# A change to a kernel

A Trainium2 kernel in raw Bass. Each change is traced through the code before it is run; then its result is given, and at the end why.

## The inputs

From the reference program:

~~~python
kernel_name = 'mk_decoder_postln_d2_seqx_r4_184c0b'
~~~

The reference program's inputs, by name, type and shape:

~~~text
x: float32 [1, 2048, 256]
ctx_768: float32 [1, 1601, 192]
L0_attn_conv_w: float32 [256, 1, 3, 3]
L0_attn_pe_w: float32 [256, 256]
L0_attn_qkv_w: float32 [768, 256]
L0_attn_out_w: float32 [256, 256]
L0_xattn_w_q: float32 [256, 1024]
L0_xattn_w_k: float32 [192, 1024]
L0_xattn_w_v: float32 [192, 1024]
L0_xattn_w_out: float32 [1024, 256]
L0_xattn_b_out: float32 [256]
L0_ffn_norm_weight: float32 [256]
L0_ffn_router_weight: float32 [16, 256]
L0_ffn_router_bias: float32 [16]
L0_ffn_fc1_weight: float32 [16, 1024, 256]
L0_ffn_fc1_bias: float32 [16, 1024]
L0_ffn_fc2_weight: float32 [16, 256, 1024]
L0_ffn_fc2_bias: float32 [16, 256]
L1_attn_wq: float32 [256, 2, 128]
L1_attn_wk: float32 [256, 2, 128]
L1_attn_wv: float32 [256, 2, 128]
L1_attn_wo: float32 [2, 128, 256]
L1_xattn_w_q: float32 [256, 256]
L1_xattn_b_q: float32 [256]
L1_xattn_w_k: float32 [192, 256]
L1_xattn_b_k: float32 [256]
L1_xattn_w_v: float32 [192, 256]
L1_xattn_b_v: float32 [256]
L1_xattn_w_o: float32 [256, 256]
L1_xattn_b_o: float32 [256]
L1_ffn_routing_token: float32 [256]
L1_ffn_gamma_light: float32 [256]
L1_ffn_w1_light: float32 [256, 128]
L1_ffn_b1_light: float32 [128]
L1_ffn_w2_light: float32 [128, 256]
L1_ffn_b2_light: float32 [256]
L1_ffn_gamma_heavy: float32 [256]
L1_ffn_w1_heavy: float32 [256, 1024]
L1_ffn_b1_heavy: float32 [1024]
L1_ffn_w2_heavy: float32 [1024, 256]
L1_ffn_b2_heavy: float32 [256]
~~~

## The kernel

This version passes the check below. Parts that the changes do not touch are left out, as marked.

~~~python
import concourse.bass as bass
import numpy as np
from concourse import mybir
from contextlib import ExitStack
F32 = mybir.dt.float32
BF16 = mybir.dt.bfloat16
F32R = mybir.dt.float32r
U32 = mybir.dt.uint32
ALU = mybir.AluOpType
ACT = mybir.ActivationFunctionType
AX = mybir.AxisListType
P = 128
T = 2048
D = 256
NT = T // P
DJ = D // P
# ... lines 17 to 19 left out
NC_ = (CTX + P - 1) // P
LAST = CTX - (NC_ - 1) * P
QG = 512
LN_EPS = 1e-5
BIG = 1e30
class Seq:
    def __init__(self, eng, sem):
        self.eng, self.sem, self.n = eng, sem, 0
    def __call__(self, ins):
        self.n += 1
        ins.then_inc(self.sem, 1)
        self.eng.wait_ge(self.sem, self.n)
FIRST = 64
def ge(eng, sem, value):
    eng.wait_ge(sem, value + FIRST)
# ... lines 35 to 40 left out
class Mem:
    def __init__(self, nc, ctx, sems):
        self.nc, self.ctx, self.sems = nc, ctx, sems
    def sb(self, name, shape, dt=F32):
        return self.ctx.enter_context(self.nc.sbuf_tensor(name, shape, dt))
    def ps(self, name, shape, dt=F32):
        return self.ctx.enter_context(self.nc.psum_tensor(name, shape, dt))
    def sem(self, name):
        self.sems.append(self.nc.alloc_semaphore(name=name))
        return self.sems[-1]
def l0_attention_heads(nc, A, G, sems):
    H, HD = 16, 16
    with ExitStack() as ctx:
        m = Mem(nc, ctx, sems)
        o_nat = G.o_nat
        qT = m.sb("qT", [P, 16, T], BF16)
        kT = m.sb("kT", [P, 8, T], BF16)
        v1 = m.sb("v1", [P, NT, 16, HD + 1], BF16)
        qp = m.sb("qp", [P, DJ, T], BF16)
# ... lines 60 to 69 stand in the diff
                    a, spot = c % 8 // 4, 4 * (c // 8) + c % 4
                    queue.dma_start(kT[64 * a:64 * a + HD, spot, cols], kp[mine, c // 8, cols]).then_inc(sem, 16)
        first, rest = slice(0, 512), slice(512, T)
        with ExitStack() as c1:
            m1 = Mem(nc, c1, sems)
            xp = m1.sb("xp", [P, DJ, T + 2])
# ... lines 76 to 102 stand in the diff
            with nc.Block() as block:
                @block.sync
                def _(sp):
                    x_in = A["xT"].rearrange("(j p) t -> p j t", p=P)
                    sp.dma_start(xp[:, :, 1:515], x_in[:, :, 0:514]).then_inc(s_in, 16)
                    sp.dma_start(cw[:, :, :], A["conv"].rearrange("(j p) k -> p j k", p=P)).then_inc(s_cw, 16)
# ... lines 109 to 119 stand in the diff
                    nc.gpsimd.memset(xp[:, :, T + 1:T + 2], 0.0).then_inc(s_edge, 1)
                    nc.gpsimd.memset(v1[:, :, :, HD:HD + 1], 1.0).then_inc(s_one, 1)
                    for c in range(16):
                        nc.gpsimd.memset(qT[:, c, :].bitcast(F32), 0.0).then_inc(s_zero, 1)
                    for c in range(8):
                        nc.gpsimd.memset(kT[:, c, :].bitcast(F32), 0.0).then_inc(s_zero, 1)
                    identities(nc, pool, G, s_set)
                @block.vector
# ... lines 128 to 139 stand in the diff
                                ins.then_inc(s_tap if i == 1 else s_conv, 1)
                    def embed(n):
                        dve.wait_ge(s_conv, 2 * n + 2)
                        for j in range(DJ):
                            dve.wait_ge(s_full, place["xs", n, j] + 1)
                            nc.vector.tensor_tensor(xs[:, j, n * 512:(n + 1) * 512], bank(("xs", n, j))[:, :],
                                                    xc[:, j, n * 512:(n + 1) * 512], ALU.add).then_inc(s_xs, 1)
                    def keys(n):
                        for j in range(DJ):
                            dve.wait_ge(s_full, place["k", n, j] + 1)
                            nc.vector.tensor_copy(kp[:, j, n * 512:(n + 1) * 512],
                                                  bank(("k", n, j))[:, :]).then_inc(s_k, 1)
                    dve.wait_ge(s_edge, 2)
                    dve.wait_ge(s_cw, 16)
                    dve.wait_ge(s_in, 16)
                    conv(0)
                    dve.wait_ge(s_in2, 16)
                    conv(1)
                    embed(0)
                    conv(2)
                    embed(1)
                    conv(3)
                    keys(0)
                    embed(2)
                    keys(1)
# ... lines 165 to 175 stand in the diff
                    for unit in order:
                        x, n, j = unit
                        wait_bank(pe_, unit)
                        if x == "xs":
                            pe_.wait_ge(s_conv, 2 * n + 2)
                        else:
                            pe_.wait_ge(s_xs, 2 * n + 2 if x != "v" else 8)
                        for k in range(DJ):
                            if x == "v":
                                mm = nc.tensor.matmul(bank(unit)[:, 0:D], xs[:, k, n * P:(n + 1) * P],
                                                      wqkv[:, k, 2 * D:3 * D], start=(k == 0), stop=(k == 1))
                                continue
                            w0 = j * P + (D if x == "k" else 0)
                            w = pe[:, k, w0:w0 + P] if x == "xs" else wqkv[:, k, w0:w0 + P]
                            src = xc if x == "xs" else xs
                            mm = nc.tensor.matmul(bank(unit)[:, :], w, src[:, k, n * 512:(n + 1) * 512],
                                                  start=(k == 0), stop=(k == 1))
# ... lines 193 to 208 stand in the diff
            NU = 4
            rows = [m2.sb(f"rows{i}", [P, T], BF16) for i in range(NU)]
            prT = [m2.sb(f"prT{i}", [P, 16, P], BF16) for i in range(NU)]
            mx = [m2.sb(f"mx{i}", [P, 2], BF16) for i in range(NU)]
            mb = [m2.sb(f"mb{i}", [P, 1]) for i in range(NU)]
            sb_ = [m2.sb(f"sums{i}", [P, 2], BF16) for i in range(2)]
# ... lines 215 to 221 stand in the diff
            def run(eng, step):
                for n in range(2 * NU):
                    step(n, n % NU)
                with eng.Fori(2, NS // NU - 1) as b:
                    for u in range(NU):
                        step(b * NU + u, u)
                for n in range(NS - NU, NS):
                    step(n, n % NU)
            with nc.Block() as block:
                @block.sync
                def _(sp):
                    sp.wait_ge(s_q, 8)
# ... lines 234 to 239 stand in the diff
                    def head(n):
                        return slice(n // 16 * P, n // 16 * P + P)
                    def scores(n, half):
                        if n == 64 and half == 0:
                            pe_.wait_ge(s_rest, 48 * 16)
                        if n >= 1:
                            pe_.wait_ge(s_rd, 2 * (n - 1) + half + 1)
                        for a in range(2):
                            rows_a = slice(64 * a, 64 * a + 64)
                            mm = nc.tensor.matmul(pS[half][:, a * 512:(a + 1) * 512], qT[rows_a, n % 16, head(n)],
                                                  kT[rows_a, 4 * half:4 * half + 4, head(n)], start=True, stop=True)
                        mm.then_inc(s_sc, 1)
                    def transposes(n, u, half):
                        pe_.wait_ge(s_df, 2 * n + half + 1)
                        if n >= 1:
                            pe_.wait_ge(s_ex, 2 * (n - 1) + half + 1)
                        for k in range(8):
                            kt = half * 8 + k
# ... lines 258 to 268 stand in the diff
                        if part == 1:
                            mm.then_inc(s_o, 1)
                    def step(n, u):
                        for half in range(2):
                            if n + 3 < NS:
                                scores(n + 3, half)
                            transposes(n, u, half)
# ... lines 276 to 282 stand in the diff
                    for n in range(NS):
                        step(n, n % NU)
                    for n in (NS - 2, NS - 1):
                        for part in range(2):
                            values(n, n % NU, part)
                @block.vector
                def _(dve):
                    def rounded(n, u, half):
                        wait(dve, s_tp, 2 * (n - NU) + 2, n - NU)
                        dve.wait_ge(s_sc, 2 * n + half + 1)
                        nc.vector.tensor_scalar(rows[u][:, half * 1024:(half + 1) * 1024], pS[half][:, :],
                                                1.0, None, ALU.mult, ALU.max,
# ... lines 295 to 298 left out
                    def sums(n, b):
                        dve.wait_ge(s_o, n + 2)
                        nc.vector.tensor_copy(sb_[b][:, :], pO[b][:, :, HD]).then_inc(s_sum, 2)
# ... lines 302 to 304 left out
                    def quotients(n, b):
                        dve.wait_ge(s_rc, n + 2)
                        nc.vector.tensor_tensor(o_nat[:, bass.ds(n % 16, 2), bass.ds((n // 16) * HD, HD)],
                                                pO[b][:, :, 0:HD],
                                                rs[b][:, :].unsqueeze(2).to_broadcast([P, 2, HD]), ALU.mult)\
                            .then_inc(s_oc, 2)
                    def step(n, u):
                        first = isinstance(n, int) and n == 0
                        outputs = u % 2 == 1 and (not isinstance(n, int) or n >= 7)
                        b = (u - 7) % NU // 2
                        if outputs:
                            sums(n - 7, b)
                        rounded(n, u, 0)
                        if not first:
                            maximum(n - 1, (u - 1) % NU)
                        if outputs:
                            recip(n - 7, b)
                        rounded(n, u, 1)
                        if outputs:
                            quotients(n - 7, b)
                    run(dve, step)
                    maximum(NS - 1, NU - 1)
                    for n in (NS - 6, NS - 4, NS - 2):
                        for part in (sums, recip, quotients):
                            part(n, n % NU // 2)
                @block.gpsimd
                def _(pool):
                    def step(n, u):
                        pool.wait_ge(s_mx, n + 1)
                        pool.sem_inc(s_go, 1)
                        for half in range(2):
                            r = rows[u][:, half * 1024:(half + 1) * 1024]
                            nc.gpsimd.tensor_scalar(r, r, -1.0, mb[u][:, 0:1], ALU.mult, ALU.add).then_inc(s_df, 1)
                    run(pool, step)
                @block.scalar
                def _(act):
                    def step(n, u):
                        wait(act, s_o, n - NU + 1, n - NU)
                        for half in range(2):
# ... lines 344 to 350 stand in the diff
def setup(nc, m, G, sems):
    G.ident = m.sb("ident", [P, P])
    G.ident_b = m.sb("ident_b", [P, P], BF16)
    G.ones = m.sb("ones", [P, P])
    G.ones_b = m.sb("ones_b", [P, P], BF16)
    G.scratch = m.sb("scratch", [P, 1])
def identities(nc, pool, G, s_set):
    nc.gpsimd.memset(G.ident[:, :], 0.0).then_inc(s_set, 1)
    nc.gpsimd.memset(G.ones[:, :], 1.0).then_inc(s_set, 1)
    nc.gpsimd.memset(G.ones_b[:, :], 1.0).then_inc(s_set, 1)
# ... lines 361 to 366 left out
def l0_attention_out(nc, A, G, sems):
    with ExitStack() as ctx:
# ... lines 369 to 374 left out
        pX = [m.ps(f"pX{i}", [P, 2 * P], BF16) for i in range(2)]
        pY = [m.ps(f"pY{i}", [P, 2, D]) for i in range(2)]
        pZ = [m.ps(f"pZ{i}", [P, 2, D]) for i in range(2)]
        pV = [m.ps(f"p0pV{i}", [P, 512]) for i in range(2)]
# ... lines 379 to 383 left out
        with nc.Block() as block:
# ... lines 385 to 390 left out
            def _(pe_):
                def values(t):
                    for a in range(2):
                        if t >= 1:
                            pe_.wait_ge(s_vc, 2 * t - 1 + a)
                        for j in range(2):
                            mm = nc.tensor.matmul(pV[a][:, :], G.ctxT[:, j, t * P:(t + 1) * P],
# ... lines 398 to 409 left out
                def transposes(c):
                    for b in range(2):
                        if c >= 1:
                            pe_.wait_ge(s_zc, 2 * c - 1 + b)
                        for i in range(2):
                            t = 4 * c + 2 * b + i
                            pe_.wait_ge(s_nm, t + 1)
                            for j in range(DJ):
                                mm = nc.tensor.transpose(pZ[b][:, j, i * P:(i + 1) * P],
                                                         G.xN[:, t, j * P:(j + 1) * P], G.ident[:, :])
# ... lines 420 to 446 left out
            def _(act):
                def values(t):
                    for a in range(2):
                        act.wait_ge(s_v, 2 * t + a + 1)
                        nc.scalar.activation(G.v_all[:, t, a * 512:(a + 1) * 512], pV[a][:, :], ACT.Copy)\
# ... lines 452 to 456 left out
                def transposed(c):
                    for b in range(2):
                        t = 4 * c + 2 * b
                        act.wait_ge(s_z, 2 * c + b + 1)
                        nc.scalar.activation(G.xT[:, :, t * P:(t + 2) * P], pZ[b][:, :, :], ACT.Copy).then_inc(s_zc, 1)
                for c in range(0, 16, 2):
                    act.wait_ge(s_t, c + 1)
                    nc.scalar.activation(oT_rc[:, :, c, :], pX[0][:, :].rearrange("p (j n) -> p j n", j=DJ), ACT.Copy)\
# ... lines 465 to 481 left out
            def _(dve):
                def statistics(c):
                    for b in range(2):
                        t = 4 * c + 2 * b
                        both = G.xN[:, t:t + 2, :]
# ... lines 487 to 489 left out
                        for i in range(2):
                            nc.vector.bn_stats(st[:, t + i, :], G.xN[:, t + i, :]).then_inc(s_st, 1)
                            dve.wait_ge(s_st, t + i + 1)
                            nc.vector.bn_aggr(mv[:, t + i, :], st[:, t + i, :]).then_inc(s_mv, 1)
                def normalised(c):
# ... lines 495 to 498 left out
                    for t in range(4 * c, 4 * c + 4):
                        nc.vector.tensor_scalar(G.xN[:, t, :], G.xN[:, t, :], mv[:, t, 0:1], rstd[:, t:t + 1],
                                                ALU.subtract, ALU.mult).then_inc(s_nm, 1)
# ... lines 502 to 515 left out
def l0_cross_heads(nc, A, G, sems):
    H, HD = 16, 64
# ... lines 518 to 520 left out
    STEPS = GROUPS * NK
# ... lines 522 to 531 left out
        before = done(g, kt - 1) if kt else done(g - 1, NK - 1)
# ... lines 533 to 549 left out
    first = [("k", 0, r) for r in range(4)] + [("q", 0), ("q", 1)]
    later = [("v", t, a) for t in range(6, NC_) for a in range(2)]
    for i in range(done(-1, 0)):
        first.append(("max", i))
        if i % 3 == 0 and i // 3 < len(later):
            first.append(later[i // 3])
        if i == MX + 3:
            first.append(("shift", 0))
# ... lines 558 to 562 left out
    with ExitStack() as ctx:
# ... lines 564 to 587 left out
        pO = m.ps("x0pO", [P, QG])
        s_w, s_wv = [m.sem(f"x0_weights{i}") for i in "01"], m.sem("x0_wv")
        s_full, s_free = [m.sem(f"x0_slotfull{i}") for i in "012"], [m.sem(f"x0_slotfree{i}") for i in "012"]
        s_set, s_st, s_ex, s_pv = m.sem("x0_set"), m.sem("x0_scores"), m.sem("x0_exp"), m.sem("x0_values")
        s_hi, s_nm, s_sh, s_pa = m.sem("x0_high"), m.sem("x0_negmax"), m.sem("x0_shift"), m.sem("x0_added")
        s_oc, s_rc, s_on = m.sem("x0_outcopied"), m.sem("x0_recip"), m.sem("x0_normed")
        s_wo, s_bo, s_res, s_stat = m.sem("x0_wo"), m.sem("x0_bo"), m.sem("x0_biasadded"), m.sem("x0_stats")
        def bank(name):
            return pM[number[name] % 3]
        def filled(ins, name):
            ins.then_inc(s_full[number[name] % 3], 1)
        def emptied(ins, name):
            ins.then_inc(s_free[number[name] % 3], 1)
        def wait_filled(eng, name):
            eng.wait_ge(s_full[number[name] % 3], number[name] // 3 + 1)
        def wait_emptied(eng, name):
            eng.wait_ge(s_free[number[name] % 3], number[name] // 3 + 1)
# ... lines 605 to 609 left out
        def wait_added(eng, n):
            eng.wait_ge(s_pa, (NK - 1) * (n // NK) + max(n % NK, 1))
        with nc.Block() as block:
# ... lines 613 to 642 left out
            def _(pool):
# ... lines 644 to 652 left out
                for t in range(NT):
                    nc.gpsimd.tensor_tensor(G.xN[:, t, :], G.xN[:, t, :], bo[:, :], ALU.add).then_inc(s_res, 1)
# ... lines 655 to 669 left out
            def _(pe_):
# ... lines 671 to 744 left out
                def values(n):
# ... lines 746 to 750 left out
                    if kt == 0 and g >= 1:
                        pe_.wait_ge(s_oc, g)
# ... lines 753 to 776 left out
            def _(dve):
# ... lines 778 to 811 left out
                def normalise(g):
                    dve.wait_ge(s_rc, 4 * (g + 1))
                    dve.wait_ge(s_oc, g + 1)
                    if g >= 2:
                        wait_filled(dve, ("out", g - 2, 1))
                    nc.vector.tensor_tensor(on[g % 2][:, :], oc[:, :], rc[:, :], ALU.mult).then_inc(s_on, 1)
# ... lines 818 to 836 left out
                def statistics(t):
                    wait_emptied(dve, ("out", GROUPS - 4 + t // 4, t % 4 // 2))
                    nc.vector.bn_stats(G.st[:, t, :], G.xN[:, t, :]).then_inc(s_stat, 1)
# ... lines 840 to 860 left out
            def _(act):
                def high(name):
# ... lines 863 to 872 left out
                    nc.scalar.activation(dst, bank(name)[:, 0:w], ACT.Copy).then_inc(s_hi, 1)
# ... lines 874 to 879 left out
                def copy_out(g):
# ... lines 881 to 883 left out
                    nc.scalar.activation(oc[:, :], pO[:, :], ACT.Copy).then_inc(s_oc, 1)
# ... lines 885 to 912 left out
def l1_cross_heads(nc, A, G, sems):
    H, HD, W = 16, 16, 32
    KV = CTX + 1
    ROWS = 64
    STEPS = NC_
# ... lines 918 to 926 left out
        before = done(u, kt - 1) if kt else done(u - 1, STEPS - 1)
# ... lines 928 to 952 left out
    first = [(x, 0, r) for x in ("q", "k") for r in range(4)] + [("v", t) for t in range(NC_)]
# ... lines 954 to 962 left out
    with ExitStack() as ctx:
# ... lines 964 to 969 left out
        v1 = m.sb("x1v", [P, NC_, H, W])
# ... lines 971 to 987 left out
        pO = m.ps("x1pO", [P, QG])
        s_in, s_wq, s_bias, s_wv, s_one, s_vset = m.sem("x1_in"), m.sem("x1_wq"), m.sem("x1_bias"), m.sem("x1_wv"), m.sem("x1_onesrow"), m.sem("x1_vset")
        s_full, s_free = [m.sem(f"x1_slotfull{i}") for i in "012"], [m.sem(f"x1_slotfree{i}") for i in "012"]
        s_st, s_ex, s_pv, s_oc = m.sem("x1_scores"), m.sem("x1_exp"), m.sem("x1_values"), m.sem("x1_outcopied")
# ... lines 992 to 995 left out
        def bank(name):
            return pM[number[name] % 3]
        def filled(ins, name):
            ins.then_inc(s_full[number[name] % 3], 1)
        def emptied(ins, name):
            ins.then_inc(s_free[number[name] % 3], 1)
        def wait_filled(eng, name):
            eng.wait_ge(s_full[number[name] % 3], number[name] // 3 + 1)
        def wait_emptied(eng, name):
            eng.wait_ge(s_free[number[name] % 3], number[name] // 3 + 1)
# ... lines 1006 to 1011 left out
        with nc.Block() as block:
            @block.sync
            def _(sp):
                sp.dma_start(wq[:, :, :], A["x1_wq"].rearrange("(j p) n -> p j n", p=P)).then_inc(s_wq, 16)
                sp.dma_start(bias[:, :], A["x1_bqk"]).then_inc(s_bias, 16)
                sp.dma_start(wk[:, :, :], A["x1_wk"].rearrange("(j p) n -> p j n", p=CJ)).then_inc(s_in, 16)
                sp.dma_start(ctxT[0:CJ, :, :], A["ctxP"].rearrange("(j p) t -> p j t", p=CJ)).then_inc(s_in, 16)
# ... lines 1019 to 1047 left out
            def _(pool):
# ... lines 1049 to 1060 left out
                nc.gpsimd.memset(v1[:, :, :, HD:W], 0.0).then_inc(s_vset, 1)
                pool.wait_ge(s_vset, 1)
                nc.gpsimd.memset(v1[:, :, :, HD:HD + 1], 1.0).then_inc(s_vset, 1)
# ... lines 1064 to 1067 left out
                for t in range(NT):
                    nc.gpsimd.tensor_tensor(G.xN[:, t, :], G.xN[:, t, :], bo[:, :], ALU.add).then_inc(s_res, 1)
            @block.tensor
            def _(pe_):
                def project(name):
# ... lines 1073 to 1075 left out
                    pe_.wait_ge(*((s_wq, 16) if x == "q" else (s_in, 32)))
# ... lines 1077 to 1104 left out
                def norm(name):
                    u = name[1]
                    pe_.wait_ge(s_oc, u + 1)
# ... lines 1108 to 1147 left out
                def values(n, part):
# ... lines 1149 to 1151 left out
                    if kt == 0:
                        if u == 0:
                            pe_.wait_ge(s_vset, 2 + NC_)
                        else:
                            pe_.wait_ge(s_oc, u)
# ... lines 1157 to 1185 left out
            def _(dve):
# ... lines 1187 to 1217 left out
                def norm(name):
# ... lines 1219 to 1221 left out
                    nc.vector.reciprocal(rc[u % 2][:, :, :], sums[:, :, :, HD]).then_inc(s_rc, 1)
# ... lines 1223 to 1251 left out
                def statistics(c):
                    for t in range(4 * c, 4 * c + 4):
                        wait_emptied(dve, ("out", 1, c, t % 4 // 2))
                        nc.vector.bn_stats(st[:, t, :], G.xN[:, t, :]).then_inc(s_bs, 1)
                        dve.wait_ge(s_bs, t + 1)
                        nc.vector.bn_aggr(mv[:, t, :], st[:, t, :]).then_inc(s_mv, 1)
                def normalised(c):
# ... lines 1259 to 1262 left out
                    for t in range(4 * c, 4 * c + 4):
                        nc.vector.tensor_scalar(G.xN[:, t, :], G.xN[:, t, :], mv[:, t, 0:1], rstd[:, t:t + 1],
                                                ALU.subtract, ALU.mult).then_inc(s_nd, 1)
# ... lines 1266 to 1285 left out
            def _(act):
# ... lines 1287 to 1303 left out
                def exponentials(u, kt, g):
                    step = u * STEPS + kt
# ... lines 1306 to 1308 left out
                    if step >= 3:
                        act.wait_ge(s_pv, step - 2)
                    nc.scalar.activation(pr[step % 3][0:r, g::2, :], pST[n % 2][0:r, :, :], ACT.Exp,
                                         scale=HD ** -0.5).then_inc(s_ex, 1)
                def copy_out(u):
# ... lines 1314 to 1316 left out
                    nc.scalar.activation(oc[u % 2][:, :], pO[:, :], ACT.Copy).then_inc(s_oc, 1)
# ... lines 1318 to 1356 left out
def l1_self_attention(nc, A, G, sems, acc_d):
    H, HD = 2, 128
# ... lines 1359 to 1389 left out
    first = project(0) + maxima(0) + project(1) + [("shift", 0)]
# ... lines 1391 to 1394 left out
    with ExitStack() as ctx:
# ... lines 1396 to 1424 left out
        pO = m.ps("a1pO", [P, QG])
        s_full, s_free = [m.sem(f"a1_full{i}") for i in range(3)], [m.sem(f"a1_free{i}") for i in range(3)]
        s_w, s_wv, s_wo = [m.sem(f"a1_w{h}") for h in range(H)], m.sem("a1_wv"), m.sem("a1_wo")
        s_rot, s_set, s_eps = [m.sem(f"a1_tables{c}") for c in range(NG)], m.sem("a1_masks"), m.sem("a1_epsset")
        s_zero, s_cos, s_sin, s_add, s_hi, s_lo = m.sem("a1_zeroed"), m.sem("a1_cos"), m.sem("a1_sin"), m.sem("a1_rotated"), m.sem("a1_high"), m.sem("a1_low")
        s_nm, s_st, s_ex, s_pv = (m.sem("a1" + k) for k in ("_negmax", "_scores", "_exp", "_values"))
        s_pa, s_oc, s_res = m.sem("a1_added"), m.sem("a1_outcopied"), m.sem("a1_residual")
        s_bs, s_mv, s_sd, s_rs, s_nd = (m.sem("a1" + k) for k in ("_stats", "_meanvar", "_dev", "_devinv", "_normed"))
        def bank(name):
            return pM[number[name] % 3]
        def filled(ins, name):
            ins.then_inc(s_full[number[name] % 3], 1)
        def emptied(ins, name):
            ins.then_inc(s_free[number[name] % 3], 1)
        def wait_filled(eng, name):
            eng.wait_ge(s_full[number[name] % 3], number[name] // 3 + 1)
        def wait_emptied(eng, name):
            eng.wait_ge(s_free[number[name] % 3], number[name] // 3 + 1)
# ... lines 1443 to 1449 left out
        with nc.Block() as block:
# ... lines 1451 to 1475 left out
            def _(pool):
                for i in range(2):
                    nc.gpsimd.memset(shift[i][:, :].bitcast(F32), 0.0).then_inc(s_zero, 1)
# ... lines 1479 to 1521 left out
            def _(pe_):
# ... lines 1523 to 1533 left out
                def value_rows(name):
                    pe_.wait_ge(s_wv, 16)
                    wait_emptied(pe_, ("z", name[1] // 2, 0))
                    wait_emptied(pe_, ("z", name[1] // 2, 1))
                    for i in range(2):
                        t = 2 * name[1] + i
                        for j in range(DJ):
                            mm = nc.tensor.matmul(bank(name)[:, i * D:(i + 1) * D], G.xT[:, j, t * P:(t + 1) * P],
                                                  wv[:, j, :], start=(j == 0), stop=(j == DJ - 1))
                    filled(mm, name)
# ... lines 1544 to 1573 left out
                def out(name):
                    _, x, b = name
                    pe_.wait_ge(s_wo, 16)
                    pe_.wait_ge(s_oc, x + 1)
# ... lines 1578 to 1620 left out
                def values(n):
# ... lines 1622 to 1624 left out
                    if u == 0 and x >= 1:
                        pe_.wait_ge(s_oc, x)
# ... lines 1627 to 1647 left out
            def _(dve):
                def rotated(name):
# ... lines 1650 to 1657 left out
                    nc.vector.tensor_tensor(mine[:, :], bank(name)[:, :], cos[:, here], ALU.mult).then_inc(s_cos, 1)
# ... lines 1659 to 1680 left out
                def shifts(name):
                    x = name[1]
                    wait_filled(dve, name)
                    dve.wait_ge(s_zero, 2)
# ... lines 1685 to 1705 left out
                def statistics(c):
                    for t in range(4 * c, 4 * c + 4):
                        wait_emptied(dve, ("out", H * c + 1, t % 4 // 2))
                        nc.vector.bn_stats(st[:, t, :], G.xN[:, t, :]).then_inc(s_bs, 1)
                        dve.wait_ge(s_bs, t + 1)
                        nc.vector.bn_aggr(mv[:, t, :], st[:, t, :]).then_inc(s_mv, 1)
                def normalised(c):
# ... lines 1713 to 1716 left out
                    for t in range(4 * c, 4 * c + 4):
                        nc.vector.tensor_scalar(G.xN[:, t, :], G.xN[:, t, :], mv[:, t, 0:1], rstd[:, t:t + 1],
                                                ALU.subtract, ALU.mult).then_inc(s_nd, 1)
                def expert_rows(c):
# ... lines 1721 to 1728 left out
                    for t in range(4 * c, 4 * c + 4):
                        nc.vector.scalar_tensor_tensor(G.xN[:, t, :], ex[:, t, 0:D], rd[:, t:t + 1], G.xN[:, t, :],
                                                       ALU.mult, ALU.add).then_inc(s_r3, 1)
                        dve.wait_ge(s_r3, t + 1)
                        nc.vector.bn_stats(st3[:, t, :], G.xN[:, t, :]).then_inc(s_b3, 1)
                        dve.wait_ge(s_b3, t + 1)
                        nc.vector.bn_aggr(mv3[:, t, :], st3[:, t, :]).then_inc(s_mv3, 1)
                def expert_normalised(c):
# ... lines 1737 to 1740 left out
                    for t in range(4 * c, 4 * c + 4):
                        nc.vector.tensor_scalar(G.xN[:, t, :], G.xN[:, t, :], mv3[:, t, 0:1], rstd3[:, t:t + 1],
                                                ALU.subtract, ALU.mult).then_inc(s_nd3, 1)
# ... lines 1744 to 1772 left out
            def _(act):
                def high(name):
# ... lines 1775 to 1780 left out
                    nc.scalar.activation(dst, ta["qk".index(kind)][:, :], ACT.Copy).then_inc(s_hi, 1)
                def value_rows(name):
                    t = 2 * name[1]
                    wait_filled(act, name)
                    emptied(nc.scalar.activation(v_all[:, t:t + 2, :], bank(name)[:, :]
                                                 .rearrange("p (t d) -> p t d", t=2), ACT.Copy), name)
# ... lines 1787 to 1807 left out
                def copy_out(x):
# ... lines 1809 to 1811 left out
                    nc.scalar.activation(oc[x % 2][:, :], pO[:, :], ACT.Copy).then_inc(s_oc, 1)
# ... lines 1813 to 1848 left out
def l0_moe(nc, A, G, sems, rows_d, acc_d):
    E, CAP, F = 16, P, 1024
    FT = F // P
    W = D + E
    AW = D + 1
    SLOTS, ROWS, BIASES = 6, 4, 4
    with ExitStack() as ctx:
# ... lines 1856 to 1873 left out
        with ExitStack() as c1:
            m1 = Mem(nc, c1, sems)
# ... lines 1876 to 1881 left out
            first, second = slice(0, E), slice(2 * E, 3 * E)
# ... lines 1883 to 1911 left out
            with nc.Block() as block:
                @block.sync
                def _(sp):
                    sp.dma_start(nw[:, :], A["moe_nw"].partition_broadcast(P)).then_inc(s_in, 16)
                    sp.dma_start(rw[:, :, :], A["moe_rwT"].rearrange("(j p) n -> p j n", p=P)).then_inc(s_in, 16)
                    sp.dma_start(rb[:, :], A["moe_rb"]).then_inc(s_in, 16)
# ... lines 1918 to 1981 left out
                def _(pe_):
                    pe_.wait_ge(s_in, 48)
# ... lines 1984 to 2011 left out
                def _(dve):
# ... lines 2013 to 2016 left out
                    def statistics(c):
                        for t in range(4 * c, 4 * c + 4):
                            nc.vector.bn_stats(G.st[:, t, :], G.xN[:, t, :]).then_inc(s_st, 1)
                            dve.wait_ge(s_st, t - 7)
                            nc.vector.bn_aggr(G.mv[:, t, :], G.st[:, t, :]).then_inc(s_mv, 1)
                    def normalised(c):
# ... lines 2023 to 2026 left out
                        for t in range(4 * c, 4 * c + 4):
                            nc.vector.tensor_scalar(G.xN[:, t, :], G.xN[:, t, :], G.mv[:, t, 0:1], rstd[:, t:t + 1],
                                                    ALU.subtract, ALU.mult).then_inc(s_nm, 1)
                    def scaled(c):
# ... lines 2031 to 2034 left out
                        for t in range(4 * c, 4 * c + 4):
                            nc.vector.scalar_tensor_tensor(xr[:, t, 0:D], G.xN[:, t, :], rr[:, t:t + 1], nw[:, :],
                                                           ALU.mult, ALU.mult).then_inc(s_xr, 1)
# ... lines 2038 to 2041 left out
                    dve.wait_ge(s_in, 48)
# ... lines 2043 to 2080 left out
        with ExitStack() as c2:
            m2 = Mem(nc, c2, sems)
# ... lines 2083 to 2201 left out
def l1_ffn(nc, A, G, sems, z_d, out_d):
# ... lines 2203 to 2214 left out
    order = [("transpose", t) for t in range(NT)]
# ... lines 2216 to 2236 left out
    with ExitStack() as ctx:
# ... lines 2238 to 2282 left out
        with nc.Block() as block:
            @block.sync
            def _(sp):
# ... lines 2286 to 2299 left out
                for q in range(4):
                    sp.wait_ge(s_nm, 4 * q + 4)
                    sp.dma_start(out_d.rearrange("(t p) d -> p t d", p=P)[:, 4 * q:4 * q + 4, :],
                                 G.xN[:, 4 * q:4 * q + 4, :]).then_inc(s_od, 16)
                sp.wait_ge(s_od, 64)
            @block.gpsimd
            def _(pool):
# ... lines 2307 to 2312 left out
                nc.gpsimd.partition_all_reduce(gm[:, :], sm[:, :], P, bass.bass_isa.ReduceOp.max).then_inc(s_gm, 1)
# ... lines 2314 to 2316 left out
                for t in range(NT):
                    pool.wait_ge(s_xn, t + 1)
                    nc.gpsimd.tensor_tensor(G.xN[:, t, :], G.xN[:, t, :], b2[:, 0:D], ALU.add).then_inc(s_pre, 1)
                for t in range(NT):
# ... lines 2321 to 2324 left out
                    nc.gpsimd.tensor_tensor(G.xN[:, t, :], G.xN[:, t, :], yb[:, t, 0:D], ALU.add).then_inc(s_yl, 1)
# ... lines 2326 to 2368 left out
            def _(act):
# ... lines 2370 to 2378 left out
                for j in range(DJ):
                    nc.scalar.activation(w1l[:, j, :], w1l[:, j, :], ACT.Copy, scale=gl[:, j:j + 1]).then_inc(s_sw, 1)
# ... lines 2381 to 2516 left out
    G = Shared()
# ... lines 2518 to 2524 left out
        G.o_nat = m.sb("o_nat", [P, NT, D], BF16)
        G.xN = m.sb("g_xN", [P, NT, D])
        G.s_x = m.sem("p0_x")
        l0_attention_heads(nc, A, G, sems)
        G.xT = m.sb("g_xT", [P, DJ, T])
        G.st, G.mv = m.sb("g_lnst", [P, NT, 6]), m.sb("g_lnmv", [P, NT, 2])
# ... lines 2531 to 2592 left out
~~~

## The check

Each version is built for the chip and then run in the instruction-level simulator with its race detector on. The run must end, and the outputs must be finite and agree with the reference within bounds. A version can fail by a data race, a semaphore race, a deadlock, NaN or inf, wrong values, a read of memory that it has not written, or a refusal by the build. The simulator fills memory that was never written with NaN and refuses most reads of bytes that still belong to an earlier tile. The race detector takes semaphore waits and drains, with what follows from them, as order. Queue order serves between TensorE's matmuls and transposes, except in the row-tile case below; on another engine it does not order a compute instruction's write after an earlier compute instruction's read, whatever the distance. It also counts as data races, when nothing orders them, two engines on one PSUM bank and 32-partition quadrant, reads included; two matmuls from different row tiles of one tiling mode into one bank and quadrant; and two Pool instructions in which different Q7 cores both read or both write the same 16 partitions, the cores being counted from each operand's start partition. A wait on an engine's compute instruction covers its earlier compute instructions. Most reads of SBUF or PSUM bytes last written under another tensor's name are refused, padding included.

## Change 1, to the kernel above

~~~diff
--- before.py
+++ after.py
@@ -60,10 +60,15 @@
         kp = m.sb("kp", [P, DJ, T], BF16)
         s_zero, s_one = m.sem("c_zeroed"), m.sem("c_one")
         s_first, s_rest = m.sem("c_rows_first"), m.sem("c_rows_rest")
-        def rows_of(queue, x, cs, cols, sem):
+        s_firstk, s_va = m.sem("c_rows_first_k"), m.sem("c_v")
+        wqkv = m.sb("wqkv", [P, DJ, 3 * D])
+        xs = G.xN[:, :, :].rearrange("p t d -> p (t d)").rearrange("p (j n) -> p j n", j=DJ)
+        def rows_of(queue, x, cs, cols, sem, zeroed=None):
             for c in cs:
                 mine = slice(16 * (c % 8), 16 * (c % 8) + 16)
                 if x == "q":
+                    if zeroed is not None:
+                        queue.wait_ge(zeroed, c + 1)
                     for a in range(2):
                         queue.dma_start(qT[64 * a:64 * a + HD, c, cols], qp[mine, c // 8, cols]).then_inc(sem, 16)
                 else:
@@ -76,27 +81,22 @@
             xc = m1.sb("xc", [P, DJ, T])
             cw = m1.sb("cw", [P, DJ, 3])
             pe = m1.sb("pe", [P, DJ, D])
-            wqkv = m1.sb("wqkv", [P, DJ, 3 * D])
             pA = [m1.ps(f"pA{i}", [P, 512]) for i in range(6)]
-            xs = xp[:, :, 0:T]
             s_in, s_in2, s_cw, s_w, s_edge, s_set = (m.sem(n) for n in ("c_in", "c_in_rest", "c_cw", "c_w", "c_edge", "set"))
             s_tap, s_conv, s_full = m.sem("c_tap"), m.sem("c_conv"), m.sem("c_unitfull")
-            s_xs, s_q, s_k, s_va, s_vd = (m.sem("c_" + k) for k in ("xs", "q", "k", "v_even", "v_odd"))
+            s_xs, s_q, s_k, s_tap0 = (m.sem("c_" + k) for k in ("xs", "q", "k", "tap_first"))
             order = [("xs", 0, 0), ("xs", 0, 1)]
             for n in range(4):
                 if n < 3:
                     order += [("xs", n + 1, 0), ("xs", n + 1, 1)]
                 order += [("q", n, 0), ("q", n, 1), ("k", n, 0), ("k", n, 1)]
-            order += [("v", t, 0) for t in range(NT)]
+            order += [("v", 0, 0)]
             place = {unit: i for i, unit in enumerate(order)}
             def bank(unit):
                 return pA[place[unit] % 6]
             def wait_emptied(eng, unit):
                 x, n, j = unit
-                if x == "v":
-                    eng.wait_ge(s_vd if n % 2 else s_va, n // 2 + 1)
-                else:
-                    eng.wait_ge({"xs": s_xs, "q": s_q, "k": s_k}[x], 2 * n + j + 1)
+                eng.wait_ge({"xs": s_xs, "q": s_q, "k": s_k}[x], 2 * n + j + 1)
             def wait_bank(eng, unit):
                 if place[unit] >= 6:
                     wait_emptied(eng, order[place[unit] - 6])
@@ -109,11 +109,8 @@
                     sp.dma_start(xp[:, :, 515:T + 1], x_in[:, :, 514:T]).then_inc(s_in2, 16)
                     sp.dma_start(pe[:, :, :], A["peT"].rearrange("(j p) n -> p j n", p=P)).then_inc(s_w, 16)
                     sp.dma_start(wqkv[:, :, :], A["qkvT"].rearrange("(j p) n -> p j n", p=P)).then_inc(s_w, 16)
-                    sp.wait_ge(s_zero, 24)
                     sp.wait_ge(s_q, 2)
-                    rows_of(sp, "q", range(16), first, s_first)
-                    sp.wait_ge(s_k, 2)
-                    rows_of(sp, "k", range(16), first, s_first)
+                    rows_of(sp, "q", range(16), first, s_first, s_zero)
                 @block.gpsimd
                 def _(pool):
                     nc.gpsimd.memset(xp[:, :, 0:1], 0.0).then_inc(s_edge, 1)
@@ -128,12 +125,12 @@
                 def _(dve):
                     def conv(n):
                         cols = slice(n * 512, (n + 1) * 512)
-                        for j in range(DJ):
-                            nc.vector.tensor_scalar(xc[:, j, cols], xp[:, j, n * 512:n * 512 + 512], cw[:, j, 0:1],
-                                                    None, ALU.mult).then_inc(s_tap, 1)
                         for i in (1, 2):
                             for j in range(DJ):
-                                dve.wait_ge(s_tap, 4 * n + 2 * (i - 1) + j + 1)
+                                if i == 1:
+                                    dve.wait_ge(s_tap0, 2 * n + j + 1)
+                                else:
+                                    dve.wait_ge(s_tap, 2 * n + j + 1)
                                 ins = nc.vector.scalar_tensor_tensor(
                                     xc[:, j, cols], xp[:, j, n * 512 + i:n * 512 + i + 512], cw[:, j, i:i + 1],
                                     xc[:, j, cols], ALU.mult, ALU.add)
@@ -165,11 +162,6 @@
                     embed(3)
                     keys(2)
                     keys(3)
-                    for t in range(1, NT, 2):
-                        dve.wait_ge(s_full, place["v", t, 0] + 1)
-                        nc.vector.tensor_copy(v1[:, t, :, 0:HD],
-                                              bank(("v", t, 0))[:, 0:D].rearrange("p (c d) -> p c d", d=HD))\
-                            .then_inc(s_vd, 1)
                 @block.tensor
                 def _(pe_):
                     pe_.wait_ge(s_w, 32)
@@ -193,16 +185,32 @@
                         mm.then_inc(s_full, 1)
                 @block.scalar
                 def _(act):
-                    for n in range(4):
+                    def first_tap(n):
+                        for j in range(DJ):
+                            nc.scalar.activation(xc[:, j, n * 512:(n + 1) * 512], xp[:, j, n * 512:n * 512 + 512],
+                                                 ACT.Copy, scale=cw[:, j, 0:1]).then_inc(s_tap0, 1)
+                    def queries(n):
                         for j in range(DJ):
                             act.wait_ge(s_full, place["q", n, j] + 1)
                             nc.scalar.activation(qp[:, j, n * 512:(n + 1) * 512], bank(("q", n, j))[:, :], ACT.Copy)\
                                 .then_inc(s_q, 1)
-                    for t in range(0, NT, 2):
-                        act.wait_ge(s_full, place["v", t, 0] + 1)
-                        nc.scalar.activation(v1[:, t, :, 0:HD],
-                                             bank(("v", t, 0))[:, 0:D].rearrange("p (c d) -> p c d", d=HD),
-                                             ACT.Copy).then_inc(s_va, 1)
+                    act.wait_ge(s_edge, 2)
+                    act.wait_ge(s_cw, 16)
+                    act.wait_ge(s_in, 16)
+                    first_tap(0)
+                    act.wait_ge(s_in2, 16)
+                    for n in range(1, 4):
+                        first_tap(n)
+                    queries(0)
+                    act.wait_ge(s_k, 2)
+                    act.wait_ge(s_zero, 24)
+                    rows_of(act, "k", range(16), first, s_firstk)
+                    for n in range(1, 4):
+                        queries(n)
+                    act.wait_ge(s_full, place["v", 0, 0] + 1)
+                    nc.scalar.activation(v1[:, 0, :, 0:HD],
+                                         bank(("v", 0, 0))[:, 0:D].rearrange("p (c d) -> p c d", d=HD),
+                                         ACT.Copy).then_inc(s_va, 1)
         with ExitStack() as c2:
             m2 = Mem(nc, c2, sems)
             NS = H * 16
@@ -215,7 +223,10 @@
             rs = [m2.sb(f"rs{i}", [P, 2]) for i in range(2)]
             pS = [m2.ps(f"pS{i}", [P, 1024]) for i in range(2)]
             pP = [m2.ps(f"pP{i}", [P, 8, P], BF16) for i in range(2)]
-            pO = [m2.ps(f"pO{i}", [P, 2, HD + 1]) for i in range(2)]
+            pOV = [m2.ps(f"pO{i}", [P, 512]) for i in range(2)]
+            pO = [b[:, 0:2 * (HD + 1)].rearrange("p (a d) -> p a d", a=2) for b in pOV]
+            pV = pOV[0][:, 256:256 + D]
+            s_vt = m.sem("a_vtile")
             s_sc, s_rd, s_mx = m.sem("a_scores"), m.sem("a_rounded"), m.sem("a_max")
             s_go, s_df, s_tp, s_ex = m.sem("a_begun"), m.sem("a_diff"), m.sem("a_transposed"), m.sem("a_exp")
             s_o, s_sum, s_rc, s_oc = m.sem("a_out"), m.sem("a_sum"), m.sem("a_recip"), m.sem("a_outcopied")
@@ -234,6 +245,7 @@
                     rows_of(sp, "q", range(16), rest, s_rest)
                     sp.wait_ge(s_k, 8)
                     rows_of(sp, "k", range(16), rest, s_rest)
+                    sp.wait_ge(s_vt, NT - 1)
                     sp.dma_start(G.xN[:, :, :], A["x"].rearrange("(t p) d -> p t d", p=P)).then_inc(G.s_x, 16)
                 @block.tensor
                 def _(pe_):
@@ -258,11 +270,20 @@
                             mm = nc.tensor.transpose(pP[half][:, k, :], rows[u][:, kt * P:(kt + 1) * P],
                                                      G.ident_b[:, :])
                         mm.then_inc(s_tp, 1)
+                    def value_tile(t):
+                        for k in range(DJ):
+                            mm = nc.tensor.matmul(pV, xs[:, k, t * P:(t + 1) * P], wqkv[:, k, 2 * D:3 * D],
+                                                  start=(k == 0), stop=(k == 1))
+                        mm.then_inc(s_vt, 1)
                     def values(n, u, part):
                         if part == 0:
                             pe_.wait_ge(s_ex, 2 * n + 2)
                             if u % 2 == 0 and n >= 4:
                                 pe_.wait_ge(s_oc, n - 2)
+                            if n % 16 == 12 and n // 16 + 1 < NT:
+                                pe_.wait_ge(s_va, n // 16 + 2)
+                            if n % 16 == 8 and n // 16 + 1 < NT:
+                                value_tile(n // 16 + 1)
                         for kt in range(8 * part, 8 * part + 8):
                             mm = nc.tensor.matmul(pO[u // 2][:, u % 2, :], prT[u][:, kt, :], v1[:, n // 16, kt, :],
                                                   start=(kt == 0), stop=(kt == 15))
@@ -276,7 +297,9 @@
                             if n >= 2:
                                 values(n - 2, (u - 2) % NU, half)
                     pe_.wait_ge(s_one, 1)
-                    pe_.wait_ge(s_first, 48 * 16)
+                    pe_.wait_ge(s_first, 32 * 16)
+                    pe_.wait_ge(s_firstk, 16 * 16)
+                    pe_.wait_ge(s_va, 1)
                     for n in range(3):
                         scores(n, 0)
                         scores(n, 1)
@@ -344,7 +367,21 @@
                             act.wait_ge(s_tp, 2 * n + half + 1)
                             nc.scalar.activation(prT[u][:, half * 8:(half + 1) * 8, :], pP[half][:, :, :], ACT.Exp,
                                                  scale=-1.0 / HD ** 0.5).then_inc(s_ex, 1)
-                    run(act, step)
+                    def value_rows(h):
+                        act.wait_ge(s_vt, h + 1)
+                        act.wait_ge(s_oc, 16 * h + 10)
+                        nc.scalar.activation(v1[:, bass.ds(h + 1, 1), :, 0:HD],
+                                             pV.rearrange("p (o c d) -> p o c d", o=1, d=HD), ACT.Copy).then_inc(s_va, 1)
+                    def head(h):
+                        for k in range(16):
+                            step(h * 16 + k, k % NU)
+                            if k == 13:
+                                value_rows(h)
+                    head(0)
+                    with act.Fori(1, NT - 1) as h:
+                        head(h)
+                    for n in range(NS - 16, NS):
+                        step(n, n % NU)
 def wait(eng, sem, value, step):
     if not isinstance(step, int) or step >= 0:
         eng.wait_ge(sem, value)
~~~

### Trace

1. The diff, hunk by hunk.
   - Setup: `s_firstk` and `s_va` are new or moved. `wqkv` moves to the outer scope. `xs` becomes a [P, 2, 2048] view of `G.xN`. `rows_of` gains `zeroed`.
   - Unit list: `order` keeps a single v unit. `s_vd` goes and `s_tap0` comes.
   - SP: it issues only the q rows, each after `s_zero` reaches c + 1.
   - DVE conv: the first tap is gone, and the waits split between `s_tap0` and `s_tap`. The odd v copies are removed.
   - ACT, block 1: first taps, queries, k-row DMAs and v tile 0.
   - PSUM, block 2: `pO` becomes views of full banks `pOV`, and `pV` is columns 256:512 of `pOV[0]`.
   - SP, block 2: the x DMA waits on `s_vt`.
   - PE, block 2: `value_tile`, new waits in `values` and new start waits.
   - ACT, block 2: `head` and `value_rows` replace `run`.

2. Does memory grow past the limit? In block 1 `wqkv` (6 KiB) was already counted, so the peak there does not move. Block 2 holds `rows` 16 KiB and `prT` 16 KiB, plus the 6 KiB. Block 1 holds `xp` 16400 B, `xc` 16384 B and `pe` 2048 B beside `wqkv`, so it stays the larger. PSUM: `pS` 4 banks, `pP` 2, `pOV` 2, which makes 8 exactly.

3. Is `xs` a sound view? `G.xN` is [P, 16, 256], 4096 floats, which equals 2 * 2048. It is created before `l0_attention_heads` is called. The name is the same for writer and reader.

4. First taps. ACT waits `s_edge` 2, `s_cw` 16 and `s_in` 16, then reads `xp` columns 0..511. Column 0 is the memset and 1..514 the DMA. For n = 1 it reads 512..1023, after `s_in2`. For n = 3 it reads 1536..2047. The scale operand is a [P, 1] column with Copy, and the Trainium skill's ScalarE page allows a per-partition pointer scale.
   On DVE, tap 1 of (n, j) waits `s_tap0` 2n+j+1, exactly the ACT count. It increments `s_tap`, now two per n, and tap 2 waits `s_tap` 2n+j+1: for n=3, j=1 that is 8 of 8. `s_conv` still rises two per n. Accumulation order is unchanged, and `xp` is no longer overwritten by `embed`.

5. Can block 1 stall? ACT issues all eight taps before `queries(0)`, so every conv can run. Places are q0 4,5; k0 6,7; xs2 8,9; q1 10,11; k1 12,13; xs3 14,15; q2 16,17; k2 18,19; q3 20,21; k3 22,23; v 24. ACT then waits `s_k` 2. `keys(0)` on DVE needs k01 at place 7, which needs `s_xs` 2 and the q/k inputs. Before it DVE runs `embed(1)`, needing xs11 at place 3. None needs `queries(1)`. Later q20 (place 16) needs `s_q` 3, which follows the DMA issue. The v unit at place 24 waits for k20, `s_k` 5, from `keys(2)`. No cycle.

6. Zeroing against row DMAs. Pool zeroes qT 0..15, then kT 0..7. SP waits c + 1 before writing `qT[..., c, ...]`, and ACT waits 24 before any kT row. Does block 2's SP, writing the rest of kT, know of the kT memsets? Its own wait reached only 16. The block exit supplies that order: the passing version had DVE reading `pA` for odd v tiles with no PE wait on `s_vd` near the end, then PE writing `pS` in those banks. That passed, so the exit orders engines. ACT's wait for 24 also precedes its exit. Closed by the exit.
   Counts: q rows 32 DMAs against `32 * 16`; k rows 16 DMAs against `16 * 16`. Each semaphore is fed by one queue, and the wait is for the total. Sources: `s_q` 2 and `s_k` 2 cover columns 0..511.

7. Does `value_tile` disturb `pO[0]`? It runs at n = 8, 24, ..., 232 in part 0, before that step's kt loop. Step 8 has u = 0, bank `pOV[0]`. Groups 4 and 5 there are finished and 6 and 7 are in the other bank, so `start=True` clears bits of no open group. The PSUM page says only bits are cleared, so the start of group 8 leaves `pV` data standing. DVE reads of the bank: PE has waited `s_oc` 6, which is `quotients(4)`. The next DVE read of that bank, `sums(8)`, waits `s_o` 10, after PE finished values 9.

8. ACT's read of `pV` is the sharp point: the same bank and quadrants as `pO[0]`. ACT waits `s_vt` h+1 and `s_oc` 16h+10. For h = 0, 10 is `quotients(8)`, so DVE has ended with groups 8 and 9, and through `s_o` PE has ended them too. Values 10 and 11 use `pOV[1]`. Values 12 returns to `pOV[0]` but first does `pe_.wait_ge(s_va, n // 16 + 2)` = 2, met only by this ACT copy (tile 0 gave 1). `sums(12)` needs `s_o` 14, so it comes later. The bank belongs to ACT alone. In head 14: `s_oc` 234, `s_vt` 15, then `s_va` 16 at n = 236. At n = 252 the guard `n // 16 + 1 < NT` is false.

9. Does ACT's stop after step 13 deadlock? `quotients(8)` is in DVE step 15. That needs `s_sc` 32, scores(15), issued in PE step 12, and `s_tp` 24, transposes 11. PE step 14 does scores 17 half 0 (DVE rounded 16, needing scores 16 from PE step 13 and transposes 12), then transposes 14 half 0, needing `s_ex` 27, which is ACT step 13. Only then does it stop at `s_va`. DVE's step 15 needs nothing behind that stop on the printed lines; `maximum(14)` is left out, but its input is rounded 14. ACT is released, then PE.

10. ACT loop coverage: `head(0)` gives 0..15, `Fori(1, 15)` gives 16..239, the tail gives 240..255. `k % NU` equals n % 4. The shapes [P, 1, 16, 16] agree on both sides; a PSUM read into a bf16 SBUF tile is legal. `16 * h` has the form of `2 * n` used on loop values. The larger body holds more register expressions; the Trainium skill does not say what limit applies.

11. v1 tile h+1 is written before values 16(h+1), through the `s_va` wait at 16h+12. Tile 0 is covered by `s_va` 1, and the ones column by `s_one`. The x DMA over `G.xN` waits `s_vt` 15; tiles 1..15 give exactly 15, so the last `xs` read is done. `wqkv` is never overwritten while in use.

12. Semaphores allocated rise by two; the total cannot be formed from the printed lines. The riskiest new access is ACT's read of `pV` in the bank of `pO[0]`. It is closed by `act.wait_ge(s_oc, 16 * h + 10)` on one side and the `s_va` wait at n % 16 == 12 on the other. No fault was found, so the forecast is a pass.

Verdict before the run: it passes the check (chance of passing: 86 in 100).

### Result

The version passed the check. It also gave the right result on a Trainium2 chip.

## Why change 1 passed

A near version failed with a data race:

~~~text
PsumBankConflict: PSUM bank conflict (core 0): Activation READ(pO0) and the earlier DVE READ(pO0) both use PSUM bank 6, partitions 0-31, and nothing orders them: the earlier instruction is DVE instruction #89 and engine Activation is only synchronized with DVE instructions through #88.
Prior Instruction I-11781 : DVE TensorCopy out=[dt.bfloat16@sums0_set:[[2, 128], [1, 2]]] in=[dt.float32@pO0_set+16:[[512, 128], [17, 2]]]  update:S[a_sum]+=2
Current Instruction I-12030 : ACT Activation wait:S[a_out]>=10 out=[dt.bfloat16@v1_set+272:[[4352, 128], [17, 16], [1, 16]]] in=[dt.float32@pO0_set+256:[[512, 128], [1, 256]], 0, 1, 0] func=ActivationFunctionType.Copy  update:S[c_v]++1
~~~

From that version to this one:

~~~diff
--- before.py
+++ after.py
@@ -370,5 +370,5 @@
                     def value_rows(h):
                         act.wait_ge(s_vt, h + 1)
-                        act.wait_ge(s_o, 16 * h + 10)
+                        act.wait_ge(s_oc, 16 * h + 10)
                         nc.scalar.activation(v1[:, bass.ds(h + 1, 1), :, 0:HD],
                                              pV.rearrange("p (o c d) -> p o c d", o=1, d=HD), ACT.Copy).then_inc(s_va, 1)
@@ -376,5 +376,5 @@
                         for k in range(16):
                             step(h * 16 + k, k % NU)
-                            if k == 12:
+                            if k == 13:
                                 value_rows(h)
                     head(0)
~~~

The risky place is ACT's read of `pV`. It is columns 256:512 of `pOV[0]`, so it shares a PSUM bank and all quadrants with `pO[0]`, which DVE reads in `sums` and `quotients`.

The near version waited `act.wait_ge(s_o, 16 * h + 10)`. At h = 0 that is 10, the value on which `sums(8)` also waits (`dve.wait_ge(s_o, n + 2)`). One PE increment therefore releases both readers. The message names this pair: DVE TensorCopy I-11781 on pO0, updating `a_sum`, and Activation I-12030 waiting `S[a_out]>=10`, both in bank 6. That it is `sums(8)` is likely.

Disjoint columns do not help. The message and the check count two engines on one bank and quadrant as a conflict, reads included, and the PSUM page reports the same on trn2.

`act.wait_ge(s_oc, 16 * h + 10)` waits instead for `quotients(8)`: five pairs, 0 to 8, add two each. That covers both DVE reads. The next use of the bank is held off by `pe_.wait_ge(s_va, n // 16 + 2)` at n = 12, and `sums(12)` needs `s_o` 14. The wait closes no cycle, because on the printed lines `quotients(8)` in DVE step 15 needs PE only through transposes 11, scores 15 and values 9, all ahead of that stop.

The trace in hindsight. The forecast was right. Step 8 decided it, with step 7 for the PE side and step 9 for the absence of a deadlock. Recounted: `s_oc` 10 is `quotients(8)`, and head 14 gives `s_oc` 234, `s_vt` 15 and `s_va` 16. Step 6 rested on a guess that the block exit orders engines, argued from the earlier version's unwaited odd v reads. Step 9 left `maximum(14)` open, its lines being left out. Step 10 left a limit on register expressions open, and step 12 the semaphore total. The simulator pass settles these for the build and the checker; the separate chip run gave the right result.

To carry over. When a tile is packed into a PSUM bank whose other columns a second engine reads, make the new reader wait on that engine's last access to the bank, not on the matmul semaphore that releases both readers.
